# A change to a kernel

A Trainium2 kernel in raw Bass. Each change is traced through the code before it is run; then its result is given, and at the end why.

## The inputs

From the reference program:

~~~python
kernel_name = 'mk_seq_preln_d1_jaxref_r4_a0181b'
_drawn_inputs = setup_inputs
def setup_inputs(seed: int=0):
    np.random.seed(seed)
    _w = jnp.asarray
    def _L0_attn_setup():
        import jax, jax.numpy as jnp
        import numpy as np
        import math
        D_MODEL = 256
        NUM_HEADS = 16
        D_K = D_MODEL // NUM_HEADS
        THETA = 10000.0
        MAX_SEQ_LEN = 512
        B, S = (2, 512)
        def _trunc_normal(key, shape, std):
            x = jax.random.normal(key, shape, dtype=jnp.float32) * std
            return jnp.clip(x, -3.0 * std, 3.0 * std)
        def _rope(x):
            seq_len, d_k = (x.shape[-2], x.shape[-1])
            freqs = 1.0 / THETA ** (jnp.arange(0, d_k, 2, dtype=jnp.float32) / d_k)
            angles = jnp.arange(seq_len, dtype=jnp.float32)[:, None] * freqs[None, :]
            cos, sin = (jnp.cos(angles), jnp.sin(angles))
            x_even, x_odd = (x[..., 0::2], x[..., 1::2])
            x_even_rot = x_even * cos - x_odd * sin
            x_odd_rot = x_even * sin + x_odd * cos
            out = jnp.stack([x_even_rot, x_odd_rot], axis=-1)
            return out.reshape(x.shape)
        key = jax.random.key(seed)
        kx, kq, kk, kv, ko = jax.random.split(key, 5)
        std = math.sqrt(2.0 / (D_MODEL + D_MODEL))
        return {'x': jax.random.normal(kx, (B, S, D_MODEL), dtype=jnp.float32), 'Wq': _trunc_normal(kq, (D_MODEL, D_MODEL), std), 'Wk': _trunc_normal(kk, (D_MODEL, D_MODEL), std), 'Wv': _trunc_normal(kv, (D_MODEL, D_MODEL), std), 'Wo': _trunc_normal(ko, (D_MODEL, D_MODEL), std)}
    _L0_attn_in = _L0_attn_setup()
    def _L0_ffn_setup():
        import jax, jax.numpy as jnp
        import numpy as np
        B, S, D = (4, 512, 256)
        N_EXPERTS, EXPERT_SIZE = (16, 64)
        WIDTH = N_EXPERTS * EXPERT_SIZE
        key = jax.random.key(seed)
        k_x, k_w1, k_w2, k_g = jax.random.split(key, 4)
        x = jax.random.normal(k_x, (B, S, D), dtype=jnp.float32)
        w1 = jax.random.normal(k_w1, (D, WIDTH), dtype=jnp.float32) / np.sqrt(D).astype(np.float32)
        b1 = jnp.zeros((WIDTH,), dtype=jnp.float32)
        w2 = jax.random.normal(k_w2, (WIDTH, D), dtype=jnp.float32) / np.sqrt(WIDTH).astype(np.float32)
        b2 = jnp.zeros((D,), dtype=jnp.float32)
        return {'x': x, 'w1': w1, 'b1': b1, 'w2': w2, 'b2': b2}
    _L0_ffn_in = _L0_ffn_setup()
    _d = {'L0_attn_x': _L0_attn_in['x'], 'L0_attn_Wq': _L0_attn_in['Wq'], 'L0_attn_Wk': _L0_attn_in['Wk'], 'L0_attn_Wv': _L0_attn_in['Wv'], 'L0_attn_Wo': _L0_attn_in['Wo'], 'L0_ffn_w1': _L0_ffn_in['w1'], 'L0_ffn_b1': _L0_ffn_in['b1'], 'L0_ffn_w2': _L0_ffn_in['w2'], 'L0_ffn_b2': _L0_ffn_in['b2']}
    _x0 = _d['L0_attn_x']
    _d['L0_attn_x'] = jax.random.normal(jax.random.fold_in(jax.random.key(seed), 1), (4, 2048, 256), dtype=_x0.dtype)
    del _x0
    return _d
def setup_inputs(seed=0):
    import zlib
    import numpy as np
    out = dict(_drawn_inputs(seed))
    spreads = {'L0_ffn_b1': (0.0, 0.1), 'L0_ffn_b2': (0.0, 0.1)}
    factors = {}
    for name, (base, spread) in spreads.items():
        noise = np.random.default_rng([zlib.crc32(name.encode()), seed]).standard_normal(out[name].shape)
        drawn = base * np.exp(spread * noise) if base else spread * noise
        out[name] = jnp.asarray(drawn.astype(out[name].dtype))
    for name, factor in factors.items():
        out[name] = (out[name] * factor).astype(out[name].dtype)
    return out
~~~

## The kernel

This version passes the check below. Parts that the changes do not touch are left out, as marked.

~~~python
from contextlib import ExitStack
import numpy as np
import concourse.bass as bass
from concourse import mybir
ALU = mybir.AluOpType
ACT = mybir.ActivationFunctionType
AX = mybir.AxisListType
F32 = mybir.dt.float32
F16 = mybir.dt.float16
P = 128
B, S, D, H, F = 4, 2048, 256, 16, 1024
DK = D // H
CH = 512
NC = S // CH
TPC = CH // P
NCHUNK = B * NC
KD = D // P
KF = F // P
G = 4
NG = H // G
GC = G * DK
NIT = B * NG
EPS = 1e-5
SX = 64.0
SH = 16.0
SQK = SX * SX
ROLE_ROWS = 3 * DK
MAXROW = ROLE_ROWS
HROWS = 64
NP = G // 2
STEPS = [(c, kb) for c in range(NC) for kb in range(TPC * (c + 1))]
# ... lines 32 to 47 stand in the diff
    for j in range(G):
        rows = slice(HROWS * (j % 2), HROWS * (j % 2) + DK)
        for qk, dst in ((0, ops.mq[rows, p, j // 2]), (1, ops.mk[rows, p, j // 2])):
            src = qk_d[bass.ds(i, 1), 0, qk, DK * j:DK * (j + 1), :].rearrange("a r t -> (a r) t")
            sp.dma_start(dst, src).then_inc(ops.m_in[p], 16)
def load_a(sp, ops, qk_d, i, p):
    for qk, roles in ((0, (0, 1, 0)), (1, (0, 0, 1))):
        for r, hl in enumerate(roles):
            for jj in range(2):
                rows = slice(HROWS * jj + DK * r, HROWS * jj + DK * (r + 1))
                dst = (ops.ak if qk else ops.aq)[rows, p]
                src = qk_d[bass.ds(i, 1), hl, qk].rearrange("a (jp jj r) t -> (a jj) r jp t", jj=2, r=DK)
                sp.dma_start(dst, src[jj]).then_inc(ops.a_in[p], 16)
def load_x(sp, ops, x, n, p):
    sp.dma_start(ops.xin[:, p], x[bass.ds(n * CH, CH), :].rearrange("(t p) d -> p t d", p=P)).then_inc(ops.x_in[p], 16)
def sums_of(att_d, i):
    return att_d[bass.ds(i, 1), :, :].rearrange("a (j r) t -> (a j) r t", r=2 * DK)[:, DK, :].rearrange(
        "j (u v) -> j u v", v=SUMS)
def rows_of(rinv_d, i):
    return rinv_d[bass.ds(i, 1), :, :].rearrange("a j (u v) -> (a j u) v", v=SUMS)
def load_att(sp, ops, att_d, rinv_d, b, cc, p):
    for g in range(NG):
        rows = slice(GC * (g % 2), GC * (g % 2 + 1))
        cols = slice(cc * CH, (cc + 1) * CH)
        out = att_d[bass.ds(NG * b + g, 1), :, cols].rearrange("a (j r) t -> (a j) r t", r=2 * DK)[:, 0:DK, :]
        rinv = rinv_d[bass.ds(NG * b + g, 1), :, cols].rearrange("a j t -> (a j) t").unsqueeze(1).to_broadcast([G, DK, CH])
        for dst, src in ((ops.o_in, out), (ops.r_in, rinv)):
            sp.dma_start(dst[rows, p, g // 2, :], src).then_inc(ops.att_in[p], 16)
def scale_outputs(nc, pool, ops, n, p, use):
    pool.wait_ge(ops.att_in[p], 16 * 2 * NG * (use + 1))
    nc.gpsimd.tensor_tensor(ops.o_in[:, p], ops.o_in[:, p], ops.r_in[:, p], ALU.mult).then_inc(ops.scaled, 1)
# ... lines 79 to 84 left out
class Operands:
    def __init__(self, nc, ctx):
        self.mq = ctx.enter_context(nc.sbuf_tensor("mq", [P, 2, NP, S], F16))
        self.mk = ctx.enter_context(nc.sbuf_tensor("mk", [P, 2, NP, S], F16))
        self.aq = ctx.enter_context(nc.sbuf_tensor("aq", [P, 2, NP, S], F16))
        self.ak = ctx.enter_context(nc.sbuf_tensor("ak", [P, 2, NP, S], F16))
        self.ident = ctx.enter_context(nc.sbuf_tensor("ident_sb", [P, P], F32))
        self.mask = ctx.enter_context(nc.sbuf_tensor("mask_sb", [P, CH], F32))
        self.const_in = ctx.enter_context(nc.semaphore("const_in"))
        self.xin = ctx.enter_context(nc.sbuf_tensor("xin3", [P, 2, TPC, D], F32))
        self.att_hi = ctx.enter_context(nc.sbuf_tensor("att_hi", [P, 2, KD, CH], F16))
        self.att_lo = ctx.enter_context(nc.sbuf_tensor("att_lo", [P, 2, KD, CH], F16))
        self.o_in = ctx.enter_context(nc.sbuf_tensor("o_in", [P, 2, KD, CH], F32))
        self.r_in = ctx.enter_context(nc.sbuf_tensor("r_in", [P, 2, KD, CH], F32))
# ... lines 99 to 101 left out
        self.x_in = [ctx.enter_context(nc.semaphore(f"x_in{p}")) for p in range(2)]
        self.att_in = [ctx.enter_context(nc.semaphore(f"att_in{p}")) for p in range(2)]
        self.m_in = [ctx.enter_context(nc.semaphore(f"m_in{p}")) for p in range(2)]
        self.a_in = [ctx.enter_context(nc.semaphore(f"a_in{p}")) for p in range(2)]
def stage1(nc, x, w_qkv, cos_d, sin_d, ident_d, mask_d, qk_d, v_d, ops):
    with ExitStack() as ctx:
        def sb(name, shape, dt):
            return ctx.enter_context(nc.sbuf_tensor(name, shape, dt))
        def sem(name):
            return ctx.enter_context(nc.semaphore(name))
        NW = 3 * D
        w_f = sb("s1_w_f", [P, KD, NW], F32)
        w_hi = sb("s1_w_hi", [P, KD, NW], F16)
        w_lo = sb("s1_w_lo", [P, KD, NW], F16)
        cos = sb("s1_cos", [P, S], F32)
        sin = sb("s1_sin", [P, S], F32)
# ... lines 118 to 125 left out
        xt_hi = sb("s1_xt_hi", [P, 2, KD, CH], F16)
        xt_lo = sb("s1_xt_lo", [P, 2, KD, CH], F16)
        rot_a = sb("s1_rot_a", [P, NG, CH], F32)
        rot_b = sb("s1_rot_b", [P, NG, CH], F32)
        r_hi = sb("s1_r_hi", [P, NG, CH], F16)
        r_lo = sb("s1_r_lo", [P, NG, CH], F16)
        vst = sb("s1_vst", [P, 2, 2, H, 2 * DK], F32)
        ps = ctx.enter_context(nc.psum_tensor("s1_ps", [P, 8, CH], F32))
        XT_BANK, QK_BANK, V_BANK = 0, 2, 6
        ident_in, w_in, trig_in = sem("s1_ident_in"), sem("s1_w_in"), sem("s1_trig_in")
        whi_done, w_done = sem("s1_whi_done"), sem("s1_w_done")
        eps_preset, v_preset, ops_preset = sem("s1_eps_preset"), sem("s1_v_preset"), sem("s1_ops_preset")
        x_in = [sem(f"s1_x_in{p}") for p in range(2)]
        stats_done, mv_done, std_done = sem("s1_stats_done"), sem("s1_mv_done"), sem("s1_std_done")
        aggregating, mean_done = sem("s1_aggregating"), sem("s1_mean_done")
        rstd_done, centred, xn_done = sem("s1_rstd_done"), sem("s1_centred"), sem("s1_xn_done")
        xt_ready, xhi_done, xlo_done = sem("s1_xt_ready"), sem("s1_xhi_done"), sem("s1_xlo_done")
        qk_ready, v_ready = sem("s1_qk_ready"), sem("s1_v_ready")
        rot_read, rotsin_done, rot_done = sem("s1_rot_read"), sem("s1_rotsin_done"), sem("s1_rot_done")
        rhi_done, rlo_done = sem("s1_rhi_done"), sem("s1_rlo_done")
        v_copied = sem("s1_v_copied")
        qk_out = [sem(f"s1_qk_out{g}") for g in range(NG)]
        v_out = [sem(f"s1_v_out{pair}") for pair in range(2)]
        block = ctx.enter_context(nc.Block())
        MANY = NC + 1
        def steps(step, engine):
            for cc in range(NC):
                step(cc, cc, 0, cc == 0, MANY)
            with engine.Fori(1, B - 1) as b:
                for cc in range(NC):
                    step(NC * b + cc, cc, b, False, MANY)
            for cc in range(NC):
                step(NCHUNK - NC + cc, cc, B - 1, False, NC - cc)
        @block.sync
        def _(sp):
            def load_x(n, p):
                sp.dma_start(xin[:, p], x[bass.ds(n * CH, CH), :].rearrange("(t p) d -> p t d", p=P)
# ... lines 163 to 168 left out
            sp.dma_start(ops.ident[:], ident_d).then_inc(ident_in, 16)
# ... lines 170 to 177 left out
            def step(n, cc, b, first, left):
                for g in range(NG):
                    sp.wait_ge(rlo_done, NG * (n + 1) + g + 1)
                    for hl, src in ((1, r_lo), (0, r_hi)):
                        dst = qk_d[bass.ds(NG * b + g, 1), hl, :, :, cc * CH:(cc + 1) * CH].rearrange(
                            "a q r t -> (a q r) t")
                        sp.dma_start(dst, src[:, g, :]).then_inc(qk_out[g], 16)
                    if g == 1 and left > 4:
                        sp.wait_ge(xn_done, n + 3)
                        load_x(n + 4, cc % 2)
                for pair in range(2):
                    sp.wait_ge(v_copied, 2 * (n + 1) + pair + 1)
                    dst = v_d[:, TPC * cc + 2 * pair:TPC * cc + 2 * pair + 2, bass.ds(NG * b, NG), :].rearrange(
                        "p t g n -> p t (g n)")
                    sp.dma_start(dst, vst[:, pair].rearrange("p t h e -> p t (h e)")).then_inc(v_out[pair], 16)
                if left == NC:
                    sp.wait_ge(ops_preset, 4)
                    for i in range(2):
                        sp.wait_ge(qk_out[i], 32 * (NC + 1))
                        load_m(sp, ops, qk_d, i, i)
                if left == NC - 1:
                    load_a(sp, ops, qk_d, 0, 0)
# ... lines 200 to 205 left out
        def _(pe):
# ... lines 207 to 233 left out
            def step(n, cc, b, first, left):
                p = cc % 2
                pe.wait_ge(xlo_done, n + 1)
                project_qk(n, p, 0)
                project_qk(n, p, 1)
                if left > 1:
                    transposes(n + 1, 1 - p)
                project_qk(n, p, 2)
                project_qk(n, p, 3)
                project_v(n, p)
# ... lines 244 to 248 left out
        def _(dve):
            def statistics(n, p, use):
                dve.wait_ge(x_in[p], 16 * (use + 1))
                for t in range(TPC):
                    nc.vector.bn_stats(stats[:, p, t, :], xin[:, p, t, :]).then_inc(stats_done, 1)
            def aggregate(n, p):
# ... lines 255 to 260 left out
                nc.vector.tensor_scalar(negmean[:, p, :], mv[:, p, :, 0], -1.0, None, ALU.mult).then_inc(mean_done, 1)
# ... lines 262 to 269 left out
            def rope(n, cc, g):
                tok = slice(cc * CH, (cc + 1) * CH)
                dve.wait_ge(qk_ready, NG * n + g + 1)
                dve.wait_ge(rlo_done, NG * n + g + 1)
                nc.vector.tensor_tensor(rot_a[:, g], ps[:, QK_BANK + g], cos[:, tok], ALU.mult)
                nc.vector.stream_shuffle(rot_b[:, g], ps[:, QK_BANK + g], [r ^ 1 for r in range(32)]
# ... lines 276 to 279 left out
            def step(n, cc, b, first, left):
                p = cc % 2
                rope(n, cc, 0)
                if not first:
                    split_rot(n - 1, 2)
                rope(n, cc, 1)
                if not first:
                    split_rot(n - 1, 3)
                if left > 2:
                    statistics(n + 2, p, 2 * b + cc // 2 + 1)
                    aggregate(n + 2, p)
                rope(n, cc, 2)
                if left > 2:
                    invert_std(n + 2, p)
                if left > 1:
                    split_xt(n + 1, 1 - p)
                rope(n, cc, 3)
                split_rot(n, 0)
                split_rot(n, 1)
# ... lines 299 to 301 left out
            for n in range(2):
                statistics(n, n, 0)
                aggregate(n, n)
                if n == 1:
                    nc.vector.memset(ops.ak[:].bitcast(F32), float(np.full(2, SQK, np.float16).view(np.float32)[0])
# ... lines 307 to 310 left out
            nc.vector.scalar_tensor_tensor(w_lo[:].rearrange("p k n -> p (k n)"), w_f[:].rearrange("p k n -> p (k n)"),
                                           SX, w_hi[:].rearrange("p k n -> p (k n)"), ALU.mult, ALU.subtract
                                           ).then_inc(w_done, 1)
            dve.wait_ge(trig_in, 32)
            steps(step, dve)
# ... lines 316 to 318 left out
        def _(pool):
            nc.gpsimd.memset(vst[:], 1.0 / SX).then_inc(v_preset, 1)
            for buffer in (ops.mq, ops.mk, ops.aq):
                nc.gpsimd.memset(buffer[:].bitcast(F32), 0.0).then_inc(ops_preset, 1)
            pool.wait_ge(trig_in, 32)
            with pool.Fori(0, B) as b:
                for cc in range(NC):
                    for g in range(NG):
                        u = NG * (NC * b + cc) + g
                        tok = slice(cc * CH, (cc + 1) * CH)
                        pool.wait_ge(rot_read, u + 1 + NG)
                        nc.gpsimd.tensor_tensor(rot_b[:, g], rot_b[:, g], sin[:, tok], ALU.mult).then_inc(rotsin_done, 1)
# ... lines 331 to 333 left out
        def _(act):
# ... lines 335 to 351 left out
            def hi_xt(n, p):
                act.wait_ge(xt_ready, n + 1)
                for k in range(KD):
                    last = nc.scalar.copy(xt_hi[:, p, k], ps[:, XT_BANK + k])
# ... lines 356 to 360 left out
            def stage_v(n, pair):
                act.wait_ge(v_ready, 2 * n + pair + 1)
                act.wait_ge(v_out[pair], 16 * (n + 1))
                nc.scalar.activation(vst[:, pair, :, :, 0:DK],
                                     ps[:, V_BANK + pair].rearrange("p (t h e) -> p t h e", t=2, e=DK),
                                     ACT.Copy, scale=1.0 / SQK).then_inc(v_copied, 1)
            def step(n, cc, b, first, left):
                p = cc % 2
                if not first:
                    hi_rot(n - 1, 2)
                    stage_v(n - 1, 0)
                    hi_rot(n - 1, 3)
                    stage_v(n - 1, 1)
                if left > 1:
                    hi_xt(n + 1, 1 - p)
                if left > 2:
                    std_of(n + 2, p)
                    centre(n + 2, p)
                hi_rot(n, 0)
                if left > 2:
                    scale_rows(n + 2, p)
                hi_rot(n, 1)
            act.sem_inc(v_copied, 2)
            act.wait_ge(eps_preset, 1)
            for n in range(2):
                std_of(n, n)
                centre(n, n)
                scale_rows(n, n)
                if n == 0:
                    act.wait_ge(w_in, 16)
                    nc.scalar.activation(w_hi[:], w_f[:], ACT.Copy, scale=SX).then_inc(whi_done, 1)
                    hi_xt(0, 0)
            act.wait_ge(v_preset, 1)
            steps(step, act)
            hi_rot(NCHUNK - 1, 2)
            stage_v(NCHUNK - 1, 0)
            hi_rot(NCHUNK - 1, 3)
            stage_v(NCHUNK - 1, 1)
def stage2(nc, x, qk_d, v_d, att_d, rinv_d, weight_ds, weights, ops):
    with ExitStack() as ctx:
        def sb(name, shape, dt):
            return ctx.enter_context(nc.sbuf_tensor(name, shape, dt))
        def sem(name):
            return ctx.enter_context(nc.semaphore(name))
# ... lines 405 to 413 stand in the diff
        rinv = sb("s2_rinv", [P, 2, SUMS], F32)
        w_f = [sb(f"s2_w{q}_f", hi.shape, F32) for q, (hi, lo) in enumerate(weights)]
        ps = ctx.enter_context(nc.psum_tensor("s2_ps", [P, 8, CH], F32))
        M_BANK, NM, S_BANK, SB, O_BANK = 0, 4, 4, 3, 7
        A_DMAS = 2 * 3 * 2
        part_preset = sem("s2_part_preset")
        v_in = [sem(f"s2_v_in{p}") for p in range(2)]
        m_ready, m_read = sem("s2_m_ready"), sem("s2_m_read")
# ... lines 422 to 449 stand in the diff
            return S_BANK + (G * s + j) % SB
        def read_before(i, s, j):
# ... lines 452 to 474 stand in the diff
                sp.dma_start(dst, o_sb[:, c % 2]).then_inc(y_out[c % 2], 16)
            def load_sums(i):
                for q in range(2):
                    sp.wait_ge(y_out[q], 16 * (i + 1) * NC // 2)
                sp.dma_start(sums[:, i % 2], sums_of(att_d, i)).then_inc(sums_in, 16)
            def store_rinv(i):
# ... lines 481 to 504 stand in the diff
                    sp.wait_ge(rinv_out, 16 * NG)
# ... lines 506 to 517 stand in the diff
                iteration(i + 1, 0)
            iteration(NIT - 3, 1)
            iteration(NIT - 2, 0, load2=False)
            iteration(NIT - 1, 1, last=True, load2=False)
            store(NIT - 1, NC - 1)
            for p in range(2):
                sp.wait_ge(y_out[p], 16 * NIT * NC // 2)
# ... lines 525 to 545 stand in the diff
                q0 = max(0, kb - TPC * c) * P
                pe.wait_ge(p_done, G + read_before(i, s, j))
                rows = slice(HROWS * (j % 2), HROWS * (j % 2 + 1))
                nc.tensor.matmul(ps[:, s_bank(s, j), q0:CH], ak[rows, p, j // 2, kb * P:(kb + 1) * P],
                                 aq[rows, p, j // 2, c * CH + q0:(c + 1) * CH], start=True, stop=True
                                 ).then_inc(s_ready, 1)
            def pv_step(i, p, s, part):
                c, kb = STEPS[s]
                q0 = max(0, kb - TPC * c) * P
                half = (CH - q0) // 2
                if part == 0:
                    if kb == 0:
                        pe.wait_ge(o_copied, NC * i + c)
                    if is_diagonal(s):
                        pe.wait_ge(mask_done, G * (NDIAG * i + diagonals(s) + 1))
                    else:
                        pe.wait_ge(p_done, ST * i + G * s + G + G)
                cols = slice(q0 + half * part, q0 + half * (part + 1))
                for j in range(G):
                    last = nc.tensor.matmul(ps[32 * j:32 * j + 32, O_BANK, cols], v[:, p, kb, j, :],
                                            prob[:, s % 2, j, cols], start=kb == 0 and part == 0,
                                            stop=kb == TPC * (c + 1) - 1 and part == 1)
                if part == 1:
                    last.then_inc(pv_done, 1)
            def value_step(i, p, s, part):
                if s > 0:
# ... lines 572 to 621 stand in the diff
                    bank = bank_of(use + jj)
                    dve.wait_ge(m_ready, use + jj + 1)
                    dve.sem_inc(masking, 1)
# ... lines 625 to 673 stand in the diff
                act.wait_ge(pv_done, NS * i + CHUNK_END[c] + 1 + 2)
                act.wait_ge(y_out[c % 2], 16 * (2 * i + c // 2))
                nc.scalar.copy(o_sb[:, c % 2], ps[:, O_BANK]).then_inc(o_copied, 1)
            def iteration(i, first=False):
                for s in range(NS):
                    c, kb = STEPS[s]
                    q0 = max(0, kb - TPC * c) * P
                    act.wait_ge(pv_done, NS * i + s + 1)
                    for j in range(G):
                        act.wait_ge(s_ready, ST * i + G * s + j + 1)
                        nc.scalar.activation(prob[:, s % 2, j, q0:CH], ps[:, s_bank(s, j), q0:CH], ACT.Exp,
                                             scale=1.0 / (SQK * DK ** 0.5)).then_inc(p_done, 1)
                    if s == 0 and not first:
                        copy_o(i - 1, NC - 1)
                    for cc in range(NC):
                        if cc != LATE and s == CHUNK_END[cc] + 1:
                            copy_o(i, cc)
            act.sem_inc(p_done, G)
            iteration(0, first=True)
            for u in range(NIT // 2 - 1):
                iteration(2 * u + 1)
                iteration(2 * u + 2)
            iteration(NIT - 1)
            copy_o(NIT - 1, NC - 1)
            for n in range(2):
                hi_outputs(nc, act, ops, n, n)
        @block.gpsimd
        def _(pool):
            pool.sem_inc(pv_done, 2)
            def mask_step(i, s):
                c, kb = STEPS[s]
                q0 = (kb - TPC * c) * P
                for j in range(G):
                    block = prob[:, s % 2, j, q0:q0 + P]
                    pool.wait_ge(p_done, ST * i + G * s + j + 1 + G)
# ... lines 709 to 711 left out
            def iteration(i, last=False):
                for s in range(NS):
                    if is_diagonal(s):
                        mask_step(i, s)
                    if last and s == CHUNK_START[LATE] + 4:
                        for n in range(2):
                            scale_outputs(nc, pool, ops, n, n, 0)
            pool.wait_ge(w_in, 16 * len(w_f))
            for q, (f, (hi, lo)) in enumerate(zip(w_f, weights)):
                flat = "p k n -> p (k n)"
                f, hi, lo = f[:].rearrange(flat), hi[:].rearrange(flat), lo[:].rearrange(flat)
                nc.gpsimd.tensor_scalar(f, f, SX, None, ALU.mult).then_inc(w_scaled, 1)
# ... lines 724 to 727 left out
            for i in range(NIT):
                iteration(i, last=i == NIT - 1)
            for n in range(2):
                lo_outputs(nc, pool, ops, n, n)
def stage3(nc, x, att_d, rinv_d, weights, b1, b2, out, ops):
    with ExitStack() as ctx:
        def sb(name, shape, dt):
            return ctx.enter_context(nc.sbuf_tensor(name, shape, dt))
        def sem(name):
            return ctx.enter_context(nc.semaphore(name))
# ... lines 738 to 742 left out
        ident, xin, att_hi, att_lo, x_in = ops.ident, ops.xin, ops.att_hi, ops.att_lo, ops.x_in
# ... lines 744 to 752 left out
        xt_hi, xt_lo = sb("s3_xt_hi", [P, 2, KD, CH], F16), sb("s3_xt_lo", [P, 2, KD, CH], F16)
        h_f = sb("s3_h_f", [P, 2, CH], F32)
        h_hi, h_lo = sb("s3_h_hi", [P, 2, KF, CH], F16), sb("s3_h_lo", [P, 2, KF, CH], F16)
        y = sb("s3_y", [P, 2, TPC, D], F32)
        ps = ctx.enter_context(nc.psum_tensor("s3_ps", [P, 8, CH], F32))
        A_BANK, XT_BANK, H_BANK, Y_BANK = 0, 2, 4, 6
        w_in, preset, aggregating = sem("s3_w_in"), sem("s3_preset"), sem("s3_aggregating")
        a_ready, x2_done, x2b_done = sem("s3_a_ready"), sem("s3_x2_done"), sem("s3_x2b_done")
        stats_done, mv_done, std_done = sem("s3_stats_done"), sem("s3_mv_done"), sem("s3_std_done")
        rstd_done, xn_done = sem("s3_rstd_done"), sem("s3_xn_done")
        xt_ready, xhi_done, xlo_done = sem("s3_xt_ready"), sem("s3_xhi_done"), sem("s3_xlo_done")
        h_ready, h_done, hhi_done, hlo_done = sem("s3_h_ready"), sem("s3_h_done"), sem("s3_hhi_done"), sem("s3_hlo_done")
        y_ready, y_done = sem("s3_y_ready"), sem("s3_y_done")
        last_sums_in, last_rinv_done = sem("s3_last_sums_in"), sem("s3_last_rinv_done")
        last_rinv_out = sem("s3_last_rinv_out")
        y_out = [sem(f"s3_y_out{p}") for p in range(2)]
# ... lines 769 to 771 left out
        def _(sp):
            def step(b, cc, last):
                n, p = NC * b + cc, cc % 2
                if not (last and cc >= NC - 2):
                    sp.wait_ge(x2_done, 2 * (n + 1) + 2)
                    load_x(sp, ops, x, n + 2, p)
                    sp.wait_ge(ops.att_lo_done, n + 1)
                    if cc + 2 < NC:
                        load_att(sp, ops, att_d, rinv_d, b, cc + 2, p)
                    else:
                        load_att(sp, ops, att_d, rinv_d, b + 1, cc + 2 - NC, p)
                for pair in range(2):
                    sp.wait_ge(y_done, 2 * n + pair + 1 + 2)
                    sp.dma_start(out[bass.ds(n * CH + pair * 2 * P, 2 * P), :].rearrange("(t p) d -> p t d", p=P),
                                 y[:, p, 2 * pair:2 * pair + 2]).then_inc(y_out[p], 16)
            sp.dma_start(b1_in[:], b1).then_inc(w_in, 16)
            sp.dma_start(b2_all[:], b2.rearrange("(a d) -> a d", a=1).to_broadcast([P, D])).then_inc(w_in, 16)
            sp.dma_start(last_sums[:], sums_of(att_d, NIT - 1)).then_inc(last_sums_in, 16)
            sp.wait_ge(last_rinv_done, 1)
            sp.dma_start(rows_of(rinv_d, NIT - 1), last_rinv[:]).then_inc(last_rinv_out, 16)
            sp.wait_ge(last_rinv_out, 16)
            with sp.Fori(0, B - 1) as b:
                for cc in range(NC):
                    step(b, cc, False)
            for cc in range(NC):
                step(B - 1, cc, True)
# ... lines 798 to 800 left out
        def _(pe):
# ... lines 802 to 841 left out
            def step(n, p, last=False):
                ffn1(n, p)
                if not last:
                    project(n + 1, 1 - p)
                pe.wait_ge(hlo_done, KF * (n + 1) + 2)
                for tt in range(TPC):
                    if tt == TPC - 1 and not last:
                        transposes(n + 1, 1 - p)
                    ffn2_tile(n, p, tt)
# ... lines 851 to 858 left out
        def _(dve):
            def residual(n, p, use):
                dve.wait_ge(x_in[p], 16 * (use + 1))
                for pair in range(2):
                    dve.wait_ge(a_ready, 2 * n + pair + 1)
                    dve.wait_ge(x2b_done, n + 1)
                    nc.vector.scalar_tensor_tensor(x2[:, p, 2 * pair:2 * pair + 2].rearrange("p t d -> p (t d)"),
                                                   ps[:, A_BANK + pair], 1.0 / SQK,
                                                   xin[:, p, 2 * pair:2 * pair + 2].rearrange("p t d -> p (t d)"),
                                                   ALU.mult, ALU.add).then_inc(x2_done, 1)
# ... lines 869 to 895 left out
            def output(n, p, use, pair):
                dve.wait_ge(y_ready, 2 * n + pair + 1)
                dve.wait_ge(x2b_done, n + 1 + 2)
                dve.wait_ge(y_out[p], 32 * (use + 1))
                nc.vector.scalar_tensor_tensor(y[:, p, 2 * pair:2 * pair + 2].rearrange("p t d -> p (t d)"),
                                               ps[:, Y_BANK + pair], 1.0 / (SH * SX),
                                               x2b[:, p, 2 * pair:2 * pair + 2].rearrange("p t d -> p (t d)"),
                                               ALU.mult, ALU.add).then_inc(y_done, 1)
            def step(n, p, use, next_use, last=False):
                for f in range(KF):
                    split_h(n, p, f)
                if not last:
                    residual(n + 1, 1 - p, next_use)
                    statistics(n + 1, 1 - p)
                    normalize(n + 1, 1 - p)
                output(n, p, use, 0)
                if not last:
                    split_xt(n + 1, 1 - p)
                output(n, p, use, 1)
# ... lines 915 to 922 left out
            nc.vector.tensor_scalar(b1_s[:], b1_in[:], SH, None, ALU.mult).then_inc(preset, 1)
# ... lines 924 to 935 left out
        def _(act):
# ... lines 937 to 945 left out
            def relu(n, f):
                act.wait_ge(h_ready, KF * n + f + 1)
                act.wait_ge(hlo_done, KF * n + f + 1)
                nc.scalar.activation(h_f[:, f % 2], ps[:, H_BANK + f % 2], ACT.Relu, bias=b1_s[:, f:f + 1],
                                     scale=SH / SQK).then_inc(h_done, 1)
            def step(n, p, last=False, prepare=True):
                for f in range(KF):
                    relu(n, f)
                if not last:
                    std_of(n + 1, 1 - p)
                    hi_xt(n + 1, 1 - p)
                if prepare:
                    act.wait_ge(a_ready, 2 * n + 2)
                    hi_outputs(nc, act, ops, n + 2, p)
# ... lines 960 to 992 left out
def layer(nc, x, wqkv, wo, w1, b1, w2, b2, cos_d, sin_d, ident_d, mask_d, out):
    qk_d = nc.dram_tensor("qk_scratch", (NIT, 2, 2, GC, S), F16, kind="Internal").ap()
# ... lines 995 to 1037 left out
~~~

## The check

Each version is built for the chip and then run in the instruction-level simulator with its race detector on. The run must end, and the outputs must be finite and agree with the reference within bounds. A version can fail by a data race, a semaphore race, a deadlock, NaN or inf, wrong values, a read of memory that it has not written, or a refusal by the build. The simulator fills memory that was never written with NaN and refuses most reads of bytes that still belong to an earlier tile.

## Change 1, to the kernel above

~~~diff
--- before.py
+++ after.py
@@ -32,16 +32,24 @@
 NS = len(STEPS)
 CHUNK_END = [max(s for s in range(NS) if STEPS[s][0] == c) for c in range(NC)]
 CHUNK_START = [min(s for s in range(NS) if STEPS[s][0] == c) for c in range(NC)]
-HALF_STEP = CHUNK_END[NC // 2 - 1] + 1
 UNITS = G * NS
 NDIAG = NC * TPC
 SUMS = G * S // P
 MASKED = -1e30
+LAG = NS // 2
 def is_diagonal(s):
     c, kb = STEPS[s]
     return kb >= TPC * c
 def diagonals(s):
     return sum(is_diagonal(t) for t in range(s))
+def max_tiles():
+    def tile(c, kb):
+        return (TPC * (c + 1) - 1 - (kb - TPC * c), c) if kb >= TPC * c else (TPC * c + kb // c, kb % c)
+    diagonal = iter([tile(c, kb) for c, kb in STEPS if kb >= TPC * c])
+    full = iter([tile(c, kb) for c, kb in STEPS if kb < TPC * c])
+    return [next(diagonal if is_diagonal((m - LAG) % NS) else full) for m in range(NS)]
+MAX_TILES = max_tiles()
+MAX_END = [max(m for m in range(NS) if MAX_TILES[m][0] // TPC == c) + 1 for c in range(NC)]
 def terms(a_hi, a_lo, b_hi, b_lo):
     return ((a_hi, b_hi), (a_hi, b_lo), (a_lo, b_hi))
 def load_m(sp, ops, qk_d, i, p):
@@ -405,9 +413,9 @@
         ident, mask = ops.ident, ops.mask
         mq, mk, aq, ak, m_in, a_in = ops.mq, ops.mk, ops.aq, ops.ak, ops.m_in, ops.a_in
         v = sb("s2_v", [P, 2, S // P, G, 2 * DK], F32)
-        part = sb("s2_part", [P, 2, G, 8, NC], F32)
-        qmax = sb("s2_qmax", [P, 2, G * 8], F32)
-        nrow = sb("s2_nrow", [G * 8, 2, P], F16)
+        part = sb("s2_part", [P, NC, 2, NP, TPC, NC], F32)
+        qmax = sb("s2_qmax", [P, NC, G * TPC], F32)
+        nrow = sb("s2_nrow", [G * TPC, NC, P], F16)
         prob = sb("s2_prob", [P, 2, G, CH], F32)
         o_sb = sb("s2_o", [P, 2, CH], F32)
         sums = sb("s2_sums", [P, 2, SUMS], F32)
@@ -422,28 +430,28 @@
         qmax_done = sem("s2_qmax_done")
         w_in, w_scaled, whi_done, w_done = sem("s2_w_in"), sem("s2_w_scaled"), sem("s2_whi_done"), sem("s2_w_done")
         masking, selecting = sem("s2_masking"), sem("s2_selecting")
-        rows_in = [sem(f"s2_rows_in{h}") for h in range(2)]
+        rows_in = [sem(f"s2_rows_in{c}") for c in range(NC)]
         s_ready, p_done, mask_done = sem("s2_s_ready"), sem("s2_p_done"), sem("s2_mask_done")
         pv_done, o_copied = sem("s2_pv_done"), sem("s2_o_copied")
         sums_in, rinv_done, rinv_out = sem("s2_sums_in"), sem("s2_rinv_done"), sem("s2_rinv_out")
         y_out = [sem(f"s2_y_out{p}") for p in range(2)]
         ROWS_TILES = 2
-        M_BEFORE, M_ITER = UNITS + ROWS_TILES, UNITS + 2 * ROWS_TILES
-        ROWS2_STEP, ROWS1_STEP = CHUNK_START[1] + 1, HALF_STEP + 1
+        ROWS_DMAS = G
         RINV_STEP = CHUNK_START[2] + 4
         LATE = NC - 1
         ST = G * NS
-        def rows_before(s):
-            return ROWS_TILES * ((s > ROWS2_STEP) + (s > ROWS1_STEP))
-        def m_use(i, s, j):
-            return M_BEFORE + i * M_ITER + G * s + j + rows_before(s)
-        def rows_use(i, half):
-            s = (ROWS1_STEP, ROWS2_STEP)[half]
-            return M_BEFORE + i * M_ITER + G * (s + 1) + ROWS_TILES * (half == 0)
-        def second_rows_use(i, last):
-            return M_BEFORE + i * M_ITER if last else rows_use(i, 1)
-        def first_use(s, j):
-            return G * s + j + ROWS_TILES * (s > ROWS1_STEP)
+        STEPS_M = NIT * NS
+        def rows_after(t):
+            return [(t // NS, c) for c in range(NC) if t % NS == MAX_END[c]] if t % NS else \
+                [(t // NS - 1, c) for c in range(NC) if t > 0 and MAX_END[c] == NS]
+        rows_before = [0]
+        for t in range(STEPS_M + 1):
+            rows_before.append(rows_before[-1] + len(rows_after(t)))
+        def m_use(t, j):
+            return G * t + j + ROWS_TILES * rows_before[t]
+        def rows_use(i, c):
+            t = NS * i + MAX_END[c]
+            return G * min(t + 1, STEPS_M) + ROWS_TILES * (rows_before[t] + rows_after(t).index((i, c)))
         def bank_of(use):
             return M_BANK + use % NM
         def s_bank(s, j):
@@ -452,23 +460,22 @@
             u = G * s + j
             last_in_bank = u - SB if u >= SB else max(t for t in range(ST) if t % SB == u) - ST
             return ST * i + last_in_bank + 1
-        def qtile(s):
-            c, kb = STEPS[s]
-            if is_diagonal(s):
-                return TPC * (c + 1) - 1 - (kb - TPC * c), c
-            return TPC * c + kb // c, kb % c
+        RANK = [sum(e < MAX_END[c] for e in MAX_END) for c in range(NC)]
+        def crosses_diagonal(qt, kc):
+            return kc == qt // TPC
         block = ctx.enter_context(nc.Block())
         @block.sync
         def _(sp):
             def load_v(i, p):
                 sp.dma_start(v[:, p].rearrange("p k j e -> p k (j e)"),
                              v_d[:, :, bass.ds(i, 1), :].rearrange("p k a n -> p k (a n)")).then_inc(v_in[p], 16)
-            def rows(i, p, half, use):
-                sp.wait_ge(m_read, NM + use + ROWS_TILES)
+            def rows(i, c):
+                sp.wait_ge(m_read, NM + rows_use(i, c) + ROWS_TILES)
                 for j in range(G):
                     row = HROWS * (j % 2) + MAXROW
-                    sp.dma_start(aq[row:row + 1, p, j // 2, half * S // 2:(half + 1) * S // 2],
-                                 nrow[8 * j:8 * j + 8, half, :]).then_inc(rows_in[half], 16)
+                    k = TPC * (NP * (j % 2) + j // 2)
+                    sp.dma_start(aq[row:row + 1, i % 2, j // 2, c * CH:(c + 1) * CH], nrow[k:k + TPC, c, :]
+                                 ).then_inc(rows_in[c], 16)
             def store(i, c):
                 sp.wait_ge(o_copied, NC * i + c + 1)
                 dst = att_d[bass.ds(i, 1), :, c * CH:(c + 1) * CH].rearrange("a p t -> (a p) t")
@@ -481,24 +488,25 @@
                 sp.wait_ge(rinv_done, i + 1)
                 sp.dma_start(rows_of(rinv_d, i), rinv[:, i % 2]).then_inc(rinv_out, 16)
             def iteration(i, p, first=False, last=False, load2=True):
-                if load2:
-                    sp.wait_ge(m_ready, M_BEFORE + i * M_ITER)
-                    load_m(sp, ops, qk_d, i + 2, p)
-                rows(i, p, 1, second_rows_use(i, last))
                 if not first:
                     store(i - 1, NC - 1)
+                rows(i, 1)
                 if not last:
                     if not first:
                         sp.wait_ge(pv_done, NS * i + 2)
                     load_a(sp, ops, qk_d, i + 1, 1 - p)
                     load_v(i + 1, 1 - p)
+                rows(i, 2)
                 if not first:
                     load_sums(i - 1)
                 store(i, 0)
-                if not last:
-                    rows(i + 1, 1 - p, 0, rows_use(i, 0))
+                store(i, 1)
                 if not first:
                     store_rinv(i - 1)
+                if load2:
+                    sp.wait_ge(m_ready, m_use(NS * (i + 1) - 1, G - 1) + 1)
+                    load_m(sp, ops, qk_d, i + 2, p)
+                rows(i, 3)
                 if last:
                     for q in range(2):
                         sp.wait_ge(y_out[q], 16 * NG * NC // 2)
@@ -506,12 +514,13 @@
                     for n in range(2):
                         load_x(sp, ops, x, n, n)
                         load_att(sp, ops, att_d, rinv_d, 0, n, n)
-                store(i, 1)
                 store(i, 2)
+                if not last:
+                    rows(i + 1, 0)
             load_v(0, 0)
             for dst, src in zip(w_f, weight_ds):
                 sp.dma_start(dst[:], src.rearrange("(k p) n -> p k n", p=P)).then_inc(w_in, 16)
-            rows(0, 0, 0, first_use(ROWS1_STEP, G))
+            rows(0, 0)
             iteration(0, 0, first=True)
             for i in range(1, NIT - 3, 2):
                 iteration(i, 1)
@@ -525,21 +534,25 @@
             sp.wait_ge(rinv_out, 16 * (NIT - 1))
         @block.tensor
         def _(pe):
-            def max_pair(p, s, pair, use):
-                qt, kc = qtile(s)
+            def max_pair(t, pair):
+                p, use = t // NS % 2, m_use(t, 2 * pair)
+                if pair == 0 and t % NS == 0:
+                    pe.wait_ge(m_in[p], 128 * (t // NS // 2 + 1))
+                qt, kc = MAX_TILES[t % NS]
                 w = min(CH, (qt + 1) * P - kc * CH)
                 for jj in range(2):
                     rows = slice(HROWS * jj, HROWS * (jj + 1))
-                    if is_diagonal(s):
+                    if crosses_diagonal(qt, kc):
                         pe.wait_ge(m_read, use + jj + 1)
                     elif jj == 0:
                         pe.wait_ge(m_read, use + 2)
                     nc.tensor.matmul(ps[:, bank_of(use + jj), 0:w], mq[rows, p, pair, qt * P:(qt + 1) * P],
                                      mk[rows, p, pair, kc * CH:kc * CH + w], start=True, stop=True).then_inc(m_ready, 1)
-            def max_rows(half, use, qmax_count):
-                pe.wait_ge(qmax_done, qmax_count)
+            def max_rows(i, c):
+                use = rows_use(i, c)
+                pe.wait_ge(qmax_done, NC * i + RANK[c] + 1)
                 pe.wait_ge(m_read, use + ROWS_TILES)
-                nc.tensor.transpose(ps[0:G * 8, bank_of(use), 0:P], qmax[:, half, :], ident[:]
+                nc.tensor.transpose(ps[0:G * TPC, bank_of(use), 0:P], qmax[:, c, :], ident[:]
                                     ).then_inc(m_ready, ROWS_TILES)
             def score_tile(i, p, s, j):
                 c, kb = STEPS[s]
@@ -572,50 +585,45 @@
                     pv_step(i, p, s - 1, part)
                 elif i > 0:
                     pv_step(i - 1, 1 - p, NS - 1, part)
-            def iteration(i, p, use, last=False):
+            def iteration(i, p, use):
                 pe.wait_ge(a_in[p], A_DMAS * 16 * (use + 1))
                 pe.wait_ge(v_in[p], 16 * (use + 1))
-                pe.wait_ge(rows_in[0], 16 * G * (i + 1))
                 for s in range(NS):
-                    if s == HALF_STEP:
-                        pe.wait_ge(rows_in[1], 16 * G * (i + 1))
+                    t = NS * i + s + LAG
+                    if s in CHUNK_START:
+                        pe.wait_ge(rows_in[STEPS[s][0]], 16 * ROWS_DMAS * (i + 1))
                     score_tile(i, p, s, 0)
                     score_tile(i, p, s, 1)
-                    if not last:
-                        if s == 0:
-                            pe.wait_ge(m_in[1 - p], 128 * (use + (1 if p else 0) + 1))
-                        max_pair(1 - p, s, 0, m_use(i, s, 0))
+                    if t < STEPS_M:
+                        max_pair(t, 0)
                     score_tile(i, p, s, 2)
                     value_step(i, p, s, 0)
                     score_tile(i, p, s, 3)
-                    if not last:
-                        max_pair(1 - p, s, 1, m_use(i, s, 2))
+                    if t < STEPS_M:
+                        max_pair(t, 1)
                     value_step(i, p, s, 1)
-                    if s == ROWS2_STEP:
-                        max_rows(1, second_rows_use(i, last), 2 * i + 2)
-                    if s == ROWS1_STEP and not last:
-                        max_rows(0, rows_use(i, 0), 2 * i + 3)
-            pe.wait_ge(m_in[0], 128)
-            for s in range(NS):
+                    if t <= STEPS_M:
+                        for of, c in rows_after(t):
+                            max_rows(of, c)
+            for t in range(LAG):
                 for pair in range(NP):
-                    max_pair(0, s, pair, first_use(s, 2 * pair))
-                if s == ROWS1_STEP:
-                    max_rows(0, G * (s + 1), 1)
-            iteration(0, 0, 0)
-            for u in range(NIT // 2 - 1):
+                    max_pair(t, pair)
+                for of, c in rows_after(t):
+                    max_rows(of, c)
+            for u in range(NIT // 2):
+                iteration(2 * u, 0, u)
                 iteration(2 * u + 1, 1, u)
-                iteration(2 * u + 2, 0, u + 1)
-            iteration(NIT - 1, 1, NIT // 2 - 1, last=True)
             pv_step(NIT - 1, 1, NS - 1, 0)
             pv_step(NIT - 1, 1, NS - 1, 1)
         @block.vector
         def _(dve):
-            def max_of_step(s, pair, use):
-                qt, kc = qtile(s)
+            def max_of_pair(t, pair):
+                qt, kc = MAX_TILES[t % NS]
+                use = m_use(t, 2 * pair)
                 w = min(CH, (qt + 1) * P - kc * CH)
-                if not is_diagonal(s):
+                if not crosses_diagonal(qt, kc):
                     dve.wait_ge(m_ready, use + 2)
-                    nc.vector.tensor_reduce(part[:, qt // 8, 2 * pair:2 * pair + 2, qt % 8, kc],
+                    nc.vector.tensor_reduce(part[:, qt // TPC, :, pair, qt % TPC, kc],
                                             ps[:, bank_of(use):bank_of(use) + 2, 0:w], AX.X, ALU.max).then_inc(m_read, 2)
                     return
                 for jj in range(2):
@@ -625,49 +633,44 @@
                     nc.vector.tensor_tensor_reduce(
                         out=ps[:, bank, 0:w], in0=ps[:, bank, 0:w], in1=mask[:, CH - w:CH], scale=1.0,
                         scalar=MASKED, op0=ALU.add, op1=ALU.max,
-                        accum_out=part[:, qt // 8, 2 * pair + jj, qt % 8, kc:kc + 1]).then_inc(m_read, 1)
-            def max_of_half(half, read):
-                dve.wait_ge(m_read, read)
-                nc.vector.tensor_reduce(qmax[:, half, :], part[:, half].rearrange("p j q k -> p (j q) k"), AX.X, ALU.max
+                        accum_out=part[:, qt // TPC, jj, pair, qt % TPC, kc:kc + 1]).then_inc(m_read, 1)
+            def max_of_chunk(i, c):
+                dve.wait_ge(m_read, NM + m_use(NS * i + MAX_END[c] - 1, G - 1) + 1)
+                nc.vector.tensor_reduce(qmax[:, c, :], part[:, c].rearrange("p j n q k -> p (j n q) k"), AX.X, ALU.max
                                         ).then_inc(qmax_done, 1)
-            def rows_out(i, half, use):
+            def rows_out(i, c):
+                use = rows_use(i, c)
                 dve.wait_ge(m_ready, use + ROWS_TILES)
-                dve.wait_ge(rows_in[half], 16 * G * i)
-                nc.vector.tensor_scalar(nrow[:, half, :], ps[0:G * 8, bank_of(use), 0:P], -1.0 / SQK, None, ALU.mult
+                dve.wait_ge(rows_in[c], 16 * ROWS_DMAS * i)
+                nc.vector.tensor_scalar(nrow[:, c, :], ps[0:G * TPC, bank_of(use), 0:P], -1.0 / SQK, None, ALU.mult
                                         ).then_inc(m_read, ROWS_TILES)
             def invert_sums(i):
                 dve.wait_ge(sums_in, 16 * (i + 1))
                 if i > 1:
                     dve.wait_ge(rinv_out, 16 * (i - 1))
                 nc.vector.reciprocal(rinv[:, i % 2], sums[:, i % 2]).then_inc(rinv_done, 1)
-            def iteration(i, first=False, last=False):
-                for s in range(NS):
-                    for pair in range(NP):
-                        if not last:
-                            max_of_step(s, pair, m_use(i, s, 2 * pair))
-                    if s == ROWS2_STEP - 1:
-                        max_of_half(1, NM + M_BEFORE + i * M_ITER)
-                    if s == ROWS2_STEP:
-                        rows_out(i, 1, second_rows_use(i, last))
-                    if s == HALF_STEP and not last:
-                        max_of_half(0, NM + m_use(i, HALF_STEP, 0))
-                    if s == ROWS1_STEP and not last:
-                        rows_out(i + 1, 0, rows_use(i, 0))
-                    if s == RINV_STEP and not first:
-                        invert_sums(i - 1)
+            def step(t):
+                if t < STEPS_M:
+                    max_of_pair(t, 0)
+                if t <= STEPS_M:
+                    for of, c in rows_after(t):
+                        max_of_chunk(of, c)
+                if t < STEPS_M:
+                    max_of_pair(t, 1)
+                if t > 0 and t <= STEPS_M + 1:
+                    for of, c in rows_after(t - 1):
+                        rows_out(of, c)
             dve.sem_inc(m_read, NM)
             nc.vector.memset(part[:], -3e38).then_inc(part_preset, 1)
             dve.wait_ge(ops.const_in, 16)
             dve.wait_ge(part_preset, 1)
-            for s in range(NS):
-                for pair in range(NP):
-                    max_of_step(s, pair, first_use(s, 2 * pair))
-                if s == HALF_STEP:
-                    max_of_half(0, NM + G * HALF_STEP)
-                if s == ROWS1_STEP:
-                    rows_out(0, 0, G * (s + 1))
+            for t in range(LAG):
+                step(t)
             for i in range(NIT):
-                iteration(i, first=i == 0, last=i == NIT - 1)
+                for s in range(NS):
+                    step(NS * i + s + LAG)
+                    if s == RINV_STEP and i > 0:
+                        invert_sums(i - 1)
         @block.scalar
         def _(act):
             def copy_o(i, c):
~~~

### Trace

1. Hunks in order.
- Constants: `LAG = NS // 2`, `MAX_TILES` and `MAX_END` replace `HALF_STEP`.
- Buffers: `part`, `qmax` and `nrow` are regrouped by query chunk; `nrow` becomes [16, 4, 128].
- Numbering: `rows_in` has four semaphores; `rows_after`, `rows_before`, `m_use` and `rows_use` number the PSUM uses of banks 0..3.
- SP: `rows(i, c)` moves [4,128] pieces of `nrow` into `aq`; `load_m`, the stores and `rows` change order.
- PE: `max_pair(t, pair)` and `max_rows(i, c)` run 20 steps ahead of the scores.
- DVE: `max_of_pair`, `max_of_chunk`, `rows_out` and a new `step(t)`.

2. Tile table. NS = 4+8+12+16 = 40 and LAG = 20. Diagonal steps are 0-3, 8-11, 20-23 and 36-39.
- m 0..3 are diagonal tiles of chunk 0.
- m 4..15 are full tiles: four of chunk 1, eight of chunk 2.
- m 16..19 are diagonals of chunk 1, and m 20..23 diagonals of chunk 2.
- m 24..39 all belong to chunk 3.

That consumes 16 diagonal and 24 full tiles, so no iterator runs dry. `MAX_END` = [4, 20, 24, 40] and `RANK` = [0,1,2,3].

3. Layout. Does the head order agree? `part[:, c, jj, pair, q, k]` gives qmax column 4*(2*jj+pair)+q. `rows` uses `k = TPC * (NP * (j % 2) + j // 2)`, the same formula with j = 2*pair+jj. The transpose gives 16 partitions of 128 columns, and four of them fill the 512 columns of an `aq` chunk. Unwritten `part` entries hold -3e38 from the memset. The layout agrees.

4. Numbering on PE. `rows_before[5]` is 1 because `rows_after(4)` = [(0,0)]. So `m_use(4,0)` = 16, `m_use(4,2)` = 18, `rows_use(0,0)` = 4*5+0 = 20, `m_use(5,0)` = 22 and `m_use(5,2)` = 24. PE issues in exactly that order: both pairs of t=4, `max_rows(0,0)`, then the pairs of t=5. `m_ready` therefore counts uses correctly: 20 after t=4, 22 after the transpose, 24 and 26 after the pairs of t=5.

5. Order on DVE. `step(4)` reads use 16, runs `max_of_chunk(0,0)`, then reads use 18. Its wait, `NM + m_use(3, 3) + 1` = 20, is already met. `step(5)` reads pair 0 (use 22), pair 1 (use 24), and only then executes `for of, c in rows_after(t - 1): rows_out(of, c)`, which is use 20. `m_read` starts at 4 from `dve.sem_inc(m_read, NM)` and goes:
- 24 after step 4,
- 26 after pair 0 of t=5,
- 28 after pair 1 of t=5,
- 30 after `rows_out(0,0)`.

Is a read count then still a statement about use numbers? Between 24 and 30 it is not: value 26 nominally means that use 20 was read, while uses 22 and 23 were read instead.

6. First consumer of that count, on SP. `rows(0, 0)` executes `sp.wait_ge(m_read, NM + rows_use(i, c) + ROWS_TILES)` = 4+20+2 = 26. It then starts four DMAs reading `nrow[k:k+TPC, 0, :]`. The value 26 is produced by the reduction of pair 0 of t=5. The only write of `nrow[:, 0, :]` is `nc.vector.tensor_scalar(nrow[:, c, :], ...)` in `rows_out(0,0)`, which completes at 30. Could another SP line order them? Ahead of `rows(0,0)` stand only `load_v` and the weight loads. The reverse wait, `dve.wait_ge(rows_in[c], 16 * ROWS_DMAS * i)`, is 0 for i=0. Nothing orders the DMA reads with the DVE write. Both touch partitions 0..15 of `nrow[:, 0, :]`, so this is a data race on SBUF. On the first trip those bytes are also unwritten.

7. Second consumer, on PE. Pair 1 of t=5 has use 24, bank 0, the bank of the transpose (20 % 4 = 0). Tile (5,0) does not cross the diagonal, so the wait is `m_read` >= 26, met before `rows_out`. The matmuls write banks 0 and 1; DVE waits for `m_ready` >= 26, reads them, and then `rows_out` reads bank 0. It finds raw scores, not the transposed maxima. That access is ordered through `m_ready`, so it is no race by itself. The softmax shift cancels in the division by the sums, and scores of a few units would not overflow, so finite `nrow` contents alone might not show in the output. The race of step 6 does not depend on that.

8. Middle trip. `rows(0,1)`: t=20, `rows_before[20]` = 1, use 84+2 = 86, and SP waits for 92. `m_read` is 4+80+2+4 = 90 after step 20, 92 after pair 0 of t=21, 94 after pair 1, and 96 after `rows_out`. The same gap of two increments appears. For later i, `rows_in` makes the DVE write wait for the previous iteration's DMAs, but the current DMAs are still released before the current write.

9. Last trip. t=640: `rows_use(15,3)` = 2560+2*63 = 2686. No pair follows it, since `t < STEPS_M` is false, so `rows_out` in `step(641)` is the next increment and the count is right there. Only the final chunk is sound.

10. Deadlock. PE pair 0 of t=5 waits for 24, pair 1 for 26, and pair 0 of t=6 (use 26) for 28; each is supplied. `max_rows(0,0)` waits for `qmax_done` 1, supplied between DVE's two pairs of step 4, and for `m_read` 22, supplied by pair 0 of that step. On SP, `rows(i,1)` depends on t=40i+20, which PE runs at s=0, and it is needed at s=4. `rows(i,2)` comes from s=4 for s=12, `rows(i,3)` from s=20 for s=24, and `rows(i+1,0)` from s=24 for the next iteration. Stores come in the order in which ACT copies. No cycle appears.

11. `load_m` into buffer p waits for `m_ready` of the last tile of t = 40(i+1)-1, after which PE reads the other buffer. `m_in[p]` of 128*(t//NS//2+1) matches eight DMAs per load. Operands: `accum_out` is [P,1], the transpose input is F32 in SBUF, and each DMA start partition is a multiple of four. `part` and `qmax` grow slightly in total, with no space concern. Nothing here suggests a build refusal.

12. Weighing. The fault in steps 5 and 6 is met first and holds on every schedule: SP's threshold 26 is reached four counts before the increment that publishes `nrow`. The first DMA may also fetch unwritten bytes, which could be reported as an uninitialised read or as NaN, but the unordered read and write of `nrow` is the direct defect. The overwritten bank 0 comes second. The forecast is a data race on `nrow`.

Verdict before the run: it fails with a data race (chance of passing: 3 in 100).

### Result

The version read memory that it had not written, or went out of bounds.

~~~text
RuntimeError: Attempt to read data for sbuf tensor s2_nrow (id: 46) accessed memory that's potentially conflicting with
  - s1_cos (line 117, 
~~~

## Trying a fix

Steps 5 and 6 found this: `rows(0, 0)` passes at `m_read` 26, four counts before `rows_out(0,0)` publishes `s2_nrow`. The DMA therefore reads never-written bytes, last used by `s1_cos`; the message is cut there. Calling `rows_out` first restores use order and also cures step 7.

~~~diff
--- before.py
+++ after.py
@@ -651,4 +651,7 @@
                 nc.vector.reciprocal(rinv[:, i % 2], sums[:, i % 2]).then_inc(rinv_done, 1)
             def step(t):
+                if t > 0 and t <= STEPS_M + 1:
+                    for of, c in rows_after(t - 1):
+                        rows_out(of, c)
                 if t < STEPS_M:
                     max_of_pair(t, 0)
@@ -658,7 +661,4 @@
                 if t < STEPS_M:
                     max_of_pair(t, 1)
-                if t > 0 and t <= STEPS_M + 1:
-                    for of, c in rows_after(t - 1):
-                        rows_out(of, c)
             dve.sem_inc(m_read, NM)
             nc.vector.memset(part[:], -3e38).then_inc(part_preset, 1)
~~~

DVE now reads uses 16 to 19, then 20 and 21, then 22, so 26 is the increment of `rows_out(0,0)` itself. PE's transpose needs only `qmax_done` and `m_read` 22, both supplied within `step(4)`, so the earlier wait closes no cycle. Pair 1 of t=5 can no longer overwrite bank 0 early. The reordered loads and stores on SP trace without a cycle; a second fault hidden there remains the main risk. Chance of passing: 86 in 100.

The patched version passed the check.

The run confirms that the reordered `step(t)` builds, ends and gives outputs within bounds; the patched version was not run on a chip. It cures the fault, because `m_read` 26 now comes from the write of `nrow` itself. It gives up no slack on DVE: the two reductions of t=5 wait for `m_ready` 24 and 26, and PE raises both counts after the 22 of the transpose. The text before the patch says that the bytes were never written and "last used by `s1_cos`". They had not yet been written as `s2_nrow`. The message names `s1_cos` as an allocation that potentially conflicts, and it is cut there. No printed place shows the same slip. The two hunks only move one block, so neither was tested alone.

## Why change 1 failed

The deciding rule is one of counting: a wait for at least a count proves that a given use was read only if the count cannot be reached without the increment of that use. Retiring the uses in the order of their numbers ensures this for the thresholds used here. It rests on the code's own arithmetic. The class of failure comes from the check, which refuses bytes that still belong to an earlier tile.

Before the change, DVE called `rows_out` after both pairs of the same step after which PE issued `max_rows`, so the retirement order matched the use numbers. The Trainium skill's architecture overview says that engines synchronize only through semaphores, so a chip could load stale bytes into the maximum rows of `aq` (not run).

The trace in hindsight. The mechanism was found in steps 5 and 6; the forecast went wrong in step 12. Step 6 had written "On the first trip those bytes are also unwritten", yet step 12 ranked "the unordered read and write of `nrow`" first. It assumed without checking that the race would be reported before the unwritten read. The release precedes the only writer, with one more DVE reduction between them, and the check refuses bytes of an earlier tile; that pointed to a refused read of unwritten memory on the first trip.

Step 8's "two increments" is wrong for t=21: its tile crosses the diagonal, so pair 1 raises `m_read` by one count twice and `rows_out` then by two, which makes three increments and four counts from 92 to 96. Step 11's "`part` and `qmax` grow slightly in total" is false: they keep 256 and 64 elements per partition, and it is `nrow` that grows, from 256 to 512.

Step 7's second fault is real in the code. The patched version does not have it, since `rows_out` now supplies the count that pair 1 of t=5 waits for. Step 7's remark that the output might not show it was not run.

To carry over. When one counting semaphore numbers uses across engines, check for each wait that its count cannot be reached without the increment it relies on. Retiring the uses in the order of their numbers is one sure way, and a swap matters only where a wait's threshold falls between the swapped increments. If an early release meets a buffer's first use, ask whether its only writer has run at all before calling it a race.
